# A change to a kernel

A Trainium2 kernel in raw Bass. Each change is traced through the code before it is run; then its result is given, and at the end why.

## The inputs

From the reference program:

~~~python
kernel_name = 'mk_macaron_d1_jaxref_r4_28c420'
~~~

The reference program's inputs, by name, type and shape:

~~~text
L0_attn_x: float32 [1, 4096, 256]
L0_attn_Wk: float32 [256, 256]
L0_attn_Wq: float32 [256, 256]
L0_attn_Wv: float32 [256, 256]
L0_attn_Wo: float32 [256, 256]
L0_attn_bo: float32 [256]
L0_attn_kln_g: float32 [16]
L0_attn_kln_b: float32 [16]
L0_attn_qln_g: float32 [16]
L0_attn_qln_b: float32 [16]
L0_ffn_base_W: float32 [256, 256]
L0_ffn_base_b: float32 [256]
L0_ffn_shared_A: float32 [16, 256]
L0_ffn_shared_B: float32 [256, 16]
L0_ffn_routed_A: float32 [6, 16, 256]
L0_ffn_routed_B: float32 [6, 256, 16]
L0_ffn_router_W: float32 [6, 256]
L0_ffn_router_b: float32 [6]
~~~

## The kernel

This version passes the check below. Parts that the changes do not touch are left out, as marked.

~~~python
import concourse.bass as bass
from concourse import mybir
from contextlib import ExitStack
import math
F32 = mybir.dt.float32
F16 = mybir.dt.float16
BF16 = mybir.dt.bfloat16
I32 = mybir.dt.int32
ALU = mybir.AluOpType
ACTF = mybir.ActivationFunctionType
AX = mybir.AxisListType
T, D = 4096, 256
P = 128
NT = T // P
NH, HS = 16, 16
NE, R = 6, 16
NR = (NE + 1) * R
NA = NR + NE
EPS = 1e-5
CH = 512
NC = T // CH
TC = CH // P
GH = 4
# ... lines 24 to 33 left out
RING = 5
XS = 4
ACC, SIDE = 6, 7
START_BANKS = (7, 5, 4, 3)
NW = 7
# ... lines 39 to 61 left out
UNITS, BATCHES = attention_units()
# ... lines 63 to 83 left out
def prepare(c):
    for k in range(3):
        yield 1.7, "moments1", (c, k)
    for a in range(2):
        yield 0.8, "scale1", (c, a)
# ... lines 89 to 94 stand in the diff
        if n > tiles[0]:
            yield 0.7, "squares", n - 1
        yield 0.3, "square", n
    yield 1.8, "value", (c, 0)
# ... lines 99 to 107 left out
    for stage in ("turnout", "projout"):
# ... lines 109 to 112 left out
def spread(items, first, last):
    items = list(items)
    total = sum(w for w, _, _ in items)
    at, steps = 0.0, {}
    for w, stage, n in items:
        steps.setdefault(first + int(at / total * max(last - first, 1)), []).append((stage, n))
# ... lines 119 to 133 stand in the diff
        for s in steps:
            yield from s.get(k, [])
def schedule():
    yield from startup()
    for stage, n in together(prepare(0), front(0, 0, 1)):
# ... lines 139 to 183 left out
        for stage, n in side[u]:
# ... lines 185 to 195 left out
    for _, stage, n in tail(NC - 1):
        yield stage, n
ORDER = list(schedule())
def general_order(c):
    if c == 0:
        yield from startup()
    else:
        for _, stage, n in front(0, 0, c):
# ... lines 204 to 211 stand in the diff
    if stage == "turnin0":
        return n <= 3
    if stage in ("turn1", "value"):
# ... lines 215 to 219 left out
    def up(self):
        self.n += 1
        return self.sem, 1
    def at(self):
        return self.sem, self.n
class Pass:
    def __init__(self, name, semaphore, order, banks, scalar, x, x_in):
        def s(q):
            return semaphore(f"{name}_{q}")
# ... lines 229 to 235 stand in the diff
        self.sq_ok, self.ss_ok, self.norm_ok, self.high_ok, self.low_ok = (s(q) for q in ("sq_ok", "ss_ok", "norm_ok", "high_ok", "low_ok"))
# ... lines 237 to 250 stand in the diff
def heads(t_):
    return t_.rearrange("p (h c) -> p h c", c=HS)
def build(nc, ap, out, always_general=False):
    ctx = ExitStack()
    with ctx:
        def sb(name, shape, dt=F32):
            return ctx.enter_context(nc.sbuf_tensor(name, shape, dt))
        def semaphore(name):
# ... lines 259 to 264 stand in the diff
        vf = sb("vf", [P, NT, NH, VL])
        ring = sb("ring", [P, RING * 2 * CH])
# ... lines 267 to 273 stand in the diff
        mx = ring[:, GEN0 + 2 * NH:GEN0 + 3 * NH]
        mh = ring[:, GEN0 + 3 * NH:GEN0 + 4 * NH].bitcast(F16)
# ... lines 276 to 285 stand in the diff
        oT = sb("oT", [P, CH])
        att = sb("att", [P, TC, D])
        ones = oT[0:2, 0:CH // 2].bitcast(F16)
        zeros = att[0:2 * NH, :, :].rearrange("p n d -> p (n d)").bitcast(F16)
        ident = sb("ident", [P, P])
        identh = sb("identh", [P, P], F16)
        idents = (ident, identh)
# ... lines 293 to 305 stand in the diff
        gain_rows = sb("gain_rows", [1, 4, HS])
        absg = sb("absg", [P, 4])
        size = sb("size", [P, 2])
        expo = sb("expo", [P, 2], I32)
# ... lines 310 to 316 left out
        lg, ex, fr, fp, rank = ([sb(f"{q}{f}", [P, TC, NE]) for f in range(2)] for q in ("lg", "ex", "fr", "fp", "rank"))
# ... lines 318 to 321 left out
        ss = sb("ss", [P, TC, 2 * NH])
# ... lines 323 to 325 left out
        ps = ctx.enter_context(nc.psum_tensor("ps", [P, 8 * CH], F32))
        def bank(b, n=1):
            return ps[:, b * CH:(b + n) * CH]
# ... lines 329 to 336 stand in the diff
            "gen_in", "gen_mm", "gen_max", "gen_tr", "gen_copy", "gen_out"))
        s_ok, exp_ok, mask_ok, pv, acc_read, bo_ok = (semaphore(q) for q in ("s_ok", "exp_ok", "mask_ok", "pv", "acc_read", "bo_ok"))
        def x_main(c):
            return x_all[:, c % XS, :, :]
        main = Pass("m", semaphore, ORDER, START_BANKS, on_scalar, x_main, lambda c: (x_in[c], 16))
        gen = Pass("g", semaphore, [q for c in range(NC) for q in general_order(c)], (SIDE,), lambda *_: False, lambda c: xg,
# ... lines 343 to 349 stand in the diff
        block = ctx.enter_context(nc.Block())
# ... lines 351 to 357 stand in the diff
            if n >= 1:
                e.wait_ge(K.ss_ok, n)
            if n >= TC and n % TC == 0:
                e.wait_ge(K.high_ok, n)
                e.wait_ge(K.low_ok, n)
            e.wait_ge(*K.done["qk", n])
            e.tensor_tensor(sq[:, :], qn[:, n % TC, :], qn[:, n % TC, :], ALU.mult).then_inc(K.sq_ok, 1)
        def low(e, K, c, b):
            k = TC * c + BLOCKS.index(b)
            e.wait_ge(K.high_ok, k + 1)
            e.tensor_tensor(split[:, 1, b, :], qT[k % 2][:, :], split[:, 0, b, :], ALU.subtract).then_inc(K.low_ok, 1)
        def weight_blocks(k):
# ... lines 370 to 392 stand in the diff
            n0 = c * TC + 2 * a
            return vf[:, n0:n0 + 2, :, 0:HS], bank(b).rearrange("p (n h c) -> p n h c", n=2, c=HS)
        @block.sync
        def _(sp):
            def load_x(c):
                sp.dma_start(x_main(c), x_v[:, c * TC:(c + 1) * TC, :]).then_inc(x_in[c], 16)
            def write_parts(K, c, b):
                k, t = TC * c + BLOCKS.index(b), slice(c * CH, (c + 1) * CH)
                sp.wait_ge(K.low_ok, k + 1)
                sp.dma_start(parts_d[:, b // 2, b % 2 * P:(b % 2 + 1) * P, t].rearrange("s p t -> p s t"), split[:, :, b, :]).then_inc(K.parts_out[b], 16)
                if b >= 2:
                    sp.wait_ge(K.parts_out[b], 16 * (c + 1))
                    rows = parts_d[:, 1, b % 2 * P:(b % 2 + 1) * P, t].rearrange("s (p e d) t -> s e d p t", p=4, e=2)
# ... lines 406 to 408 left out
            def fetch(K, c, g):
# ... lines 410 to 413 left out
                rows = parts_d[:, 0, g * GH * HS:(g + 1) * GH * HS, t].rearrange("s (p e d) t -> s e d p t", p=2, e=2)
                shifts = shift_d[:, g * GH:(g + 1) * GH, t].rearrange("s (p e) t -> e s p t", e=2)
                for e in range(2):
                    for i, s in enumerate(PARTS[0]):
                        sp.dma_start(queries[HR * e + HS * i:HR * e + HS * (i + 1), 2 * g:2 * g + 2, :], rows[s, e]).then_inc(K.q_in[g], 16)
                    sp.dma_start(queries[HR * e + SH:HR * e + SH + 2, 2 * g:2 * g + 2, :], shifts[e]).then_inc(K.q_in[g], 16)
            half = lambda w: w.rearrange("(b p) e -> p b e", p=P)
            load_x(0)
            sp.dma_start(raw_a[0:R, :], ap["shared_A"]).then_inc(W_IN[0], 16)
            sp.dma_start(raw_a[R:NR, :], ap["routed_A"].rearrange("e r d -> (e r) d")).then_inc(W_IN[0], 16)
# ... lines 424 to 436 stand in the diff
                sp.dma_start(keys[HR * e + SH:HR * e + SH + 2, :, :].rearrange("r p (k t) -> r (p k) t", t=CH),
# ... lines 438 to 443 stand in the diff
            value = sp.value_load(flag[0:1, 0:1], min_val=0, max_val=1)
            with sp.If(value == 0):
                sp.wait_ge(shift_in, 32)
                sp.wait_ge(ones_in, 32)
                for c in range(NC):
                    if c >= 1:
                        sp.wait_ge(gen_max, GEN_AT[TC * c])
# ... lines 451 to 480 left out
        def _(pool):
            def select(o, k, pattern, cm, op, fill):
                pool.memset(o, 0.0).then_inc(const, 1)
                pool.wait_ge(const, 2 * k + 1)
                pool.affine_select(out=o, in_=o, compare_op=op, fill=fill, base=0, pattern=pattern,
                                   channel_multiplier=cm).then_inc(const, 1)
            select(ident[:, :], 0, [[-1, P]], 1, ALU.not_equal, 1.0)
            select(identh[:, :], 1, [[-1, P]], 1, ALU.not_equal, 1.0)
# ... lines 489 to 494 stand in the diff
            pool.memset(att[:, :, :], 0.0).then_inc(const, 1)
            pool.memset(vf[:, :, :, HS:HS + 1], 1.0).then_inc(const, 1)
            for stage, n in ORDER:
# ... lines 498 to 509 left out
                elif stage == "mask":
                    tiles = probs[:, n % RING, :].rearrange("p (k t) -> p k t", t=P)
                    pool.wait_ge(exp_ok, n + 1)
                    for part in UNITS[n][3]:
                        m = pool.affine_select(out=tiles[:, part, :], in_=tiles[:, part, :], compare_op=ALU.is_ge, fill=0.0, base=0,
                                               pattern=[[0, len(range(8)[part])], [1, P]], channel_multiplier=-1)
                    m.then_inc(mask_ok, 1)
        @block.scalar
        def _(act):
            half = lambda w: w.rearrange("(b p) r -> p b r", p=P)
            for i, name in enumerate(["qln_g", "qln_b", "kln_g", "kln_b"]):
                act.dma_start(gain_rows[:, i, :], ap[name].rearrange("(a n) -> a n", a=1)).then_inc(rows_in, 16)
# ... lines 522 to 538 stand in the diff
                        act.wait_ge(pv, BATCH_OF[u - RING] + 1)
                    act.wait_ge(s_ok, u + 1)
                    act.activation(probs[:, u % RING, :], bank(2 * (u % SLOTS), 2), ACTF.Exp, bias=0.0, scale=1.0).then_inc(exp_ok, 1)
        @block.vector
        def _(dve):
            def rsqrt_seed(own, y, v, z):
                dve.wait_ge(*own.at())
                dve.tensor_scalar(z.bitcast(I32), v.bitcast(I32), 1, None, ALU.logical_shift_right).then_inc(*own.up())
# ... lines 547 to 576 left out
            def scale(K, ln, c, a):
# ... lines 578 to 582 left out
            def move(K, stage, n):
                dst, src = moved(stage, n, K.bank[stage, n])
                if stage == "value":
# ... lines 586 to 598 stand in the diff
                per_tile = lambda i: r[:, i, :].unsqueeze(2).broadcast_to([P, TC, NE])
                other = e_.unsqueeze(2).broadcast_to([P, TC, NE, NE])
                each = e_.unsqueeze(3).broadcast_to([P, TC, NE, NE])
                coef = [LN2 ** i / math.factorial(i) for i in range(10)]
                dve.wait_ge(*own.at())
                if k == 0:
                    dve.tensor_reduce(r[:, 0, :].unsqueeze(2), l, AX.X, ALU.max).then_inc(*own.up())
                    dve.wait_ge(*own.at())
                    dve.tensor_tensor(l, l, per_tile(0), ALU.subtract).then_inc(*own.up())
# ... lines 608 to 641 left out
                else:
                    dve.tensor_reduce(r[:, 2, :].unsqueeze(2), rank_, AX.X, ALU.add).then_inc(*own.up())
                    dve.wait_ge(*own.at())
                    dve.scalar_tensor_tensor(out=r[:, 3, :], in0=r[:, 1, :], scalar=1e-6, in1=r[:, 2, :], op0=ALU.mult, op1=ALU.add).then_inc(*own.up())
                    dve.wait_ge(*own.at())
                    dve.reciprocal(r[:, 3, :], r[:, 3, :]).then_inc(*own.up())
                    if c >= 1:
                        dve.wait_ge(K.hw_ok[f], 2 * c)
                    dve.wait_ge(*own.at())
                    dve.tensor_tensor(wt[f][:, :, 1:NE + 1], rank_, per_tile(3), ALU.mult).then_inc(K.wt_ok[f], 1)
# ... lines 652 to 670 stand in the diff
            def roots(K, c, k):
# ... lines 672 to 678 stand in the diff
            def norm(K, n):
                q = heads(qn[:, n % TC, :])
                dve.wait_ge(K.sq_ok, n + 1)
                dve.wait_ge(*K.own.at())
                dve.tensor_tensor(q, q, inv[:, n % TC, :].unsqueeze(2).broadcast_to([P, 2 * NH, HS]), ALU.mult).then_inc(K.norm_ok, 1)
            def turn_heads(K, c, b):
# ... lines 685 to 690 left out
                dve.wait_ge(K.ready, K.use["heads", (c, b)])
                g = 2 * (b // 2)
                dve.tensor_scalar(q, bank(K.bank["heads", (c, b)]), scaled[:, g:g + 1], scaled[:, g + 1:g + 2], ALU.mult, ALU.add).then_inc(K.read, 1)
                if c >= 1:
                    dve.wait_ge(K.parts_out[b], 16 * c)
# ... lines 696 to 710 stand in the diff
                    inner(K, int(stage[-1]), n)
                elif stage in ("route0", "route1"):
                    route(K, int(stage[-1]), *n)
                elif stage in ("outer0", "outer1"):
# ... lines 715 to 720 left out
                    norm(K, n)
                elif stage == "heads":
# ... lines 723 to 729 stand in the diff
                                         op0=ALU.mult, op1=ALU.add).then_inc(*own.up())
                dve.wait_ge(*own.at())
                dve.tensor_scalar(size[:, :], size[:, :], 1e-18, 1e18, ALU.max, ALU.min).then_inc(*own.up())
                dve.wait_ge(*own.at())
                dve.tensor_scalar(expo[:, :], size[:, :].bitcast(I32), 23, None, ALU.logical_shift_right).then_inc(*own.up())
# ... lines 735 to 737 left out
                dve.tensor_tensor(size[:, 0:1], size[:, 1:2], size[:, 0:1], ALU.subtract).then_inc(*own.up())
                dve.wait_ge(*own.at())
                dve.tensor_scalar(expo[:, 0:1], size[:, 0:1], 0.5, 127.0, ALU.mult, ALU.add).then_inc(*own.up())
                dve.wait_ge(*own.at())
                dve.tensor_scalar(expo[:, 1:2], expo[:, 0:1], -1.0, 254.0, ALU.mult, ALU.add).then_inc(*own.up())
                dve.wait_ge(*own.at())
                dve.tensor_scalar(size[:, :].bitcast(I32), expo[:, :], 23, None, ALU.logical_shift_left).then_inc(*own.up())
                dve.wait_ge(*own.at())
                for i in range(4):
                    dve.scalar_tensor_tensor(out=scaled[:, i:i + 1], in0=gains[:, i:i + 1], scalar=SCALE, in1=size[:, i // 2:i // 2 + 1],
# ... lines 748 to 753 stand in the diff
            dve.tensor_tensor(gain_rows[:, :, :], gain_rows[:, :, :], gain_rows[:, :, :], ALU.mult).then_inc(*own.up())
            dve.wait_ge(*own.at())
            dve.tensor_reduce(bound[:, 4:8].unsqueeze(2), gain_rows[:, :, :], AX.X, ALU.add).then_inc(*own.up())
            bv = bound[:, :].rearrange("p (k b c) -> p k b c", k=4, c=2)
            dve.wait_ge(bnd_root, 1)
            dve.scalar_tensor_tensor(out=bound[:, 12:14], in0=bv[:, 0, :, 0], scalar=float(HS) ** 0.5, in1=bv[:, 2, :, 1],
                                     op0=ALU.mult, op1=ALU.add).then_inc(*own.up())
            dve.wait_ge(*own.at())
            dve.tensor_tensor(bound[:, 14:15], bound[:, 12:13], bound[:, 13:14], ALU.mult).then_inc(*own.up())
            dve.wait_ge(*own.at())
            dve.tensor_scalar(bound[:, 15:16], bound[:, 14:15], SCALE * SCALE, -1.0 if always_general else SAFE, ALU.mult, ALU.is_le).then_inc(*own.up())
            dve.wait_ge(*own.at())
            dve.tensor_copy(flag[:, :], bound[:, 15:16]).then_inc(*own.up())
            dve.memset(bank(ACC), 0.0).then_inc(zeroed, 1)
            dve.wait_ge(*own.at())
            value = dve.value_load(flag[0:1, 0:1], min_val=0, max_val=1)
            with dve.If(value == 0):
# ... lines 771 to 779 stand in the diff
                        if stage == "weigh0":
                            weigh(dve, gen, 0, n)
                        elif stage == "heads":
                            low(dve, gen, *n)
                    for n in range(TC * c, TC * (c + 1)):
                        dve.wait_ge(*gen.own.at())
                        for i, (h, k, j0) in enumerate(GEN[n]):
                            dve.wait_ge(gen_mm, GEN_AT[n] + i + 1)
                            dve.tensor_reduce(mx2[:, h, k:k + 1], bank(0, 4)[:, 0:min(4 * CH, (n + 1) * P - j0)], AX.X, ALU.max).then_inc(gen_max, 1)
# ... lines 789 to 809 left out
            for stage, n in ORDER:
# ... lines 811 to 817 left out
                elif stage == "divide":
                    g = n % NG
                    tiles = bank(main.bank["divide", n]).rearrange("p (n q c) -> p n q c", n=TC, q=GH)
                    dve.wait_ge(main.ready, main.use["divide", n])
                    dve.reciprocal(den[:, :, :], tiles[:, :, :, HS]).then_inc(*main.own.up())
                    dve.wait_ge(*main.own.at())
                    dve.tensor_tensor(att[:, :, g * GH * HS:(g + 1) * GH * HS].rearrange("p n (q c) -> p n q c", q=GH), tiles[:, :, :, 0:HS],
                                      den[:, :, :].unsqueeze(3).broadcast_to([P, TC, GH, HS]), ALU.mult).then_inc(main.read, 1)
                elif stage == "projout":
                    c, a = n
# ... lines 828 to 834 stand in the diff
                return pe.matmul(o, lhsT, rhs, start=start, stop=stop, skip_group_check=True)
            def side_bank(K, key):
# ... lines 837 to 849 stand in the diff
                b = side_bank(K, key)
                pe.wait_ge(const, NCONST)
# ... lines 852 to 855 left out
                m.then_inc(K.ready, 1)
            def inner(K, f, c):
                key = (f"inner{f}", c)
                b = side_bank(K, key)
                pe.wait_ge(K.w_ok, 1)
                for a in range(2):
# ... lines 862 to 868 stand in the diff
                b = side_bank(K, key)
                pe.wait_ge(K.hw_ok[f], 2 * (c + 1))
                for i in range(TC):
                    m = pe.transpose(b[0:NR + 1, i * P:(i + 1) * P], h4[f][:, i, :], ident[:, :])
                m.then_inc(K.ready, 1)
            def outer(K, f, c, a):
# ... lines 875 to 897 stand in the diff
                pe.wait_ge(K.w_ok, 6)
                for i in range(2):
# ... lines 900 to 906 stand in the diff
                pe.wait_ge(K.norm_ok, TC * (c + 1))
                for i in range(TC):
                    m = pe.transpose(o[:, i * P:(i + 1) * P], qn[:, i, b * P:(b + 1) * P], ident[:, :])
                m.then_inc(K.ready, 1)
# ... lines 911 to 916 stand in the diff
                    turn(K, 1, *n)
                elif stage == "inner0":
# ... lines 919 to 961 left out
            def scores(u):
                c, g, blocks, _ = UNITS[u]
# ... lines 964 to 979 left out
            def values(b):
                c, g, units, masked, first, last = BATCHES[b]
# ... lines 982 to 992 left out
                blocks = sorted([(q0, h % GH, h, j, w, u, bk, col) for u in units for h, j, q0, w, bk, col in UNITS[u][2]])
# ... lines 994 to 998 left out
            for stage, n in ORDER:
# ... lines 1000 to 1010 left out
                elif stage == "turnout":
                    c, a = n
                    b = side_bank(main, (stage, n))
                    pe.wait_ge(*main.done["divide", NG * c + NG - 1])
# ... lines 1015 to 1017 left out
                    m.then_inc(main.ready, 1)
                elif stage == "projout":
                    c, a = n
                    b = side_bank(main, (stage, n))
# ... lines 1022 to 1029 stand in the diff
                elif stage == "inner1":
                    inner(main, 1, n)
                elif stage == "turnin1":
# ... lines 1033 to 1056 left out
~~~

## The check

Each version is built for the chip and then run in the instruction-level simulator with its race detector on. The run must end, and the outputs must be finite and agree with the reference within bounds. A version can fail by a data race, a semaphore race, a deadlock, NaN or inf, wrong values, a read of memory that it has not written, or a refusal by the build. The simulator fills memory that was never written with NaN and refuses most reads of bytes that still belong to an earlier tile.

## Change 1, to the kernel above

~~~diff
--- before.py
+++ after.py
@@ -89,6 +89,8 @@
     for a in range(2):
         yield 1.5, "turn1", (c, a)
     yield 0, "addbo", c
+    if c == 0:
+        yield 0, "balance", 0
     tiles = range(TC * c, TC * (c + 1))
     for n in tiles:
         yield 1.8, "qk", n
@@ -119,15 +121,11 @@
         at += w
     return steps
 def startup():
-    yield "weight", 0
-    yield "balance", 0
-    after = {("turn0", (0, 0)): [1, 2], ("inner0", 0): [3, 4], ("route0", (0, 2)): [5, 6]}
+    after = {("scale0", (0, 1)): [("sizes", 0)], ("turn0", (0, 1)): [("weight", 0)], ("route0", (0, 5)): [("weight", 1), ("weight", 2)],
+             ("turnin0", 0): [("sizes", 1)], ("outer0", (0, 1)): [("weight", 3), ("weight", 4), ("weight", 5), ("weight", 6)]}
     for _, stage, n in front(0, 0, 0):
         yield stage, n
-        for k in after.get((stage, n), []):
-            yield "weight", k
-        if (stage, n) == ("turnin0", 0):
-            yield "centre", 0
+        yield from after.get((stage, n), [])
 def together(*lists):
     steps = [spread(items, 0, 400) for items in lists]
     for k in range(401):
@@ -204,8 +202,9 @@
             yield stage, n
     for _, stage, n in prepare(c):
         yield stage, n
-BANK_STAGES = ("turn0", "turn1", "turn2", "inner0", "inner1", "turnin0", "turnin1", "outer0", "outer1", "qk", "value", "heads",
+BANK_STAGES = ("sizes", "turn0", "turn1", "turn2", "inner0", "inner1", "turnin0", "turnin1", "outer0", "outer1", "qk", "value", "heads",
                "divide", "turnout", "projout")
+SPLIT_STAGES = ("turn0", "turn1", "turn2", "turnin0", "turnin1", "turnout")
 def on_scalar(stage, n):
     if stage == "turn0":
         return n[0] <= 3
@@ -229,7 +228,8 @@
         self.x, self.x_in = x, x_in
         self.ready, self.read, self.read_act = s("ready"), s("read"), s("read_act")
         self.own = Step(s("own"))
-        self.w_turned, self.w_ok, self.centred = s("w_turned"), s("w_ok"), s("centred")
+        self.w_turned, self.w_high, self.w_ok, self.sid_ok = s("w_turned"), s("w_high"), s("w_ok"), s("sid_ok")
+        self.high_act = s("high_act")
         self.xn_ok = [s(f"xn_ok{i}") for i in range(3)]
         self.wt_ok = [s(f"wt_ok{i}") for i in range(2)]
         self.hw_ok = [s(f"hw_ok{i}") for i in range(2)]
@@ -237,14 +237,17 @@
         self.parts_out = [s(f"parts_out{b}") for b in range(4)]
         self.k_in = [[s(f"k_in{c}_{i}") for i in range(2)] for c in range(NC)]
         self.q_in = [s(f"q_in{g}") for g in range(NG)]
-        self.use, self.bank, self.done, self.last, self.scalar = {}, {}, {}, {}, scalar
+        self.use, self.bank, self.done, self.last, self.scalar, self.high = {}, {}, {}, {}, scalar, {}
         held, count, rotate = {}, {self.read: 0, self.read_act: 0}, True
         for stage, n in order:
             rotate = rotate and stage != "scores"
             if stage in BANK_STAGES:
                 i = len(self.use)
                 b = banks[i % len(banks)] if rotate else SIDE
-                reader = self.read_act if scalar(stage, n) else self.read
+                parts = stage in SPLIT_STAGES
+                if parts and scalar(stage, n):
+                    self.high[stage, n] = (self.high_act, len(self.high) + 1)
+                reader = self.read_act if scalar(stage, n) and not parts else self.read
                 count[reader] += 1
                 self.use[stage, n], self.bank[stage, n], self.last[stage, n] = i + 1, b, held.get(b)
                 self.done[stage, n] = held[b] = (reader, count[reader])
@@ -259,6 +262,7 @@
             return ctx.enter_context(nc.semaphore(name))
         parts_d = nc.dram_tensor("parts_d", [2, 2, NH * HS, T], F16, kind="Internal").ap()
         shift_d = nc.dram_tensor("shift_d", [2, NH, T], F16, kind="Internal").ap()
+        gains_d = nc.dram_tensor("gains_d", [4, P], F32, kind="Internal").ap()
         x_all = sb("x", [P, XS, TC, D])
         keys = sb("keys", [P, NH // 2, T], F16)
         queries = sb("queries", [P, NH // 2, CH], F16)
@@ -267,7 +271,7 @@
         probs = ring[:, :].rearrange("p (s c) -> p s c", s=RING)
         wraw = ring[:, 0:NW * 2 * D].rearrange("p (s a d) -> p s a d", s=NW, a=2)
         raw_a = wraw[:, 0, 0, :]
-        raw_b = wraw[:, 2, :, 0:NR]
+        raw_b = wraw[:, 2, :, 0:NR + 1]
         xg = ring[:, NW * 2 * D:(NW + 2) * 2 * D].rearrange("p (n d) -> p n d", n=TC)
         GEN0 = (NW + 2) * 2 * D
         mx2 = ring[:, GEN0:GEN0 + 2 * NH].rearrange("p (h k) -> p h k", h=NH)
@@ -276,10 +280,13 @@
         mT = ring[0:2 * NH, GEN0 + 4 * NH:GEN0 + 4 * NH + P // 2].bitcast(F16)
         area = [sb("area0", [P, 2 * CH]), sb("area1", [P, 4 * CH]), sb("area2", [P, 2 * CH])]
         xn = [q[:, 0:TC * D].rearrange("p (n d) -> p n d", n=TC) for q in area]
-        hT = [area[q][0:NR + 1, 0:CH] for q in (0, 2)]
+        hT = [area[q][0:NR + 1, 0:CH].bitcast(F16).rearrange("p (s t) -> p s t", s=2) for q in (0, 2)]
         h4 = [area[q][:, CH:CH + TC * (NR + 1)].rearrange("p (n c) -> p n c", n=TC) for q in (0, 2)]
         qn = area[1][:, :].rearrange("p (n c) -> p n c", n=TC)
-        xnT = [sb(f"xnT{i}", [P, 2, CH]) for i in range(3)]
+        xnT = [sb(f"xnT{i}", [P, 2, 2, CH], F16) for i in range(3)]
+        turners = xnT[2][:, :, :, :].rearrange("p s a t -> p (s a t)").bitcast(F32).rearrange("p (k c) -> p k c", c=P)
+        ones_sq = turners[:, NW, :]
+        centring = area[2][:, 0:P]
         sq = sb("sq", [P, CH])
         qT = (sq, sb("qT", [P, CH]))
         split = sb("split", [P, 2, 4, CH], F16)
@@ -293,13 +300,19 @@
         identb = sb("identb", [P, P], BF16)
         maskN = sb("maskN", [P, P], BF16)
         tri = sb("tri", [P, NE, NE], BF16)
-        baseT = sb("baseT", [P, 2, D])
-        aT = sb("aT", [P, 2, NA])
-        bT = sb("bT", [NR + 1, D])
-        qkT = sb("qkT", [P, 2, 2 * D])
-        vT = sb("vT", [P, 2, D])
-        woT = sb("woT", [P, 2, D])
-        wmean = sb("wmean", [P, 2, 2 * NH])
+        baseT = sb("baseT", [P, 2, 2, D], F16)
+        aT = sb("aT", [P, 2, 2, NA], F16)
+        bT = sb("bT", [NR + 1, 2, D], F16)
+        qkT = sb("qkT", [P, 2, 2, 2 * D], F16)
+        vT = sb("vT", [P, 2, 2, D], F16)
+        woT = sb("woT", [P, 2, 2, D], F16)
+        sums = sb("sums", [P, 8])
+        wf = sb("wf", [P, 4])
+        wi = sb("wi", [P, 4], I32)
+        wx = sb("wx", [P, 8])
+        wxi = sb("wxi", [P, 8], I32)
+        power = [sb(f"power{i}", [P, 8]) for i in range(2)]
+        epsq = sb("epsq", [P, 2])
         rb = sb("rb", [P, NE])
         bo = sb("bo", [P, D])
         gains = sb("gains", [P, 4])
@@ -329,8 +342,9 @@
         x_in = [semaphore(f"x_in{c}") for c in range(NC)]
         out_done = [semaphore(f"out_done{c}") for c in range(NC)]
         W_IN = [semaphore(f"w_in{k}") for k in range(NW)]
-        W_NEED = [48, 16, 16 * (NE + 1), 16, 16, 16, 16]
-        gains_in, rows_in, vec_in, bias_in = (semaphore(q) for q in ("gains_in", "rows_in", "vec_in", "bias_in"))
+        W_NEED = [48, 16, 16 * (NE + 3), 16, 16, 16, 16]
+        gains_in, rows_in, vec_in, gains_out = (semaphore(q) for q in ("gains_in", "rows_in", "vec_in", "gains_out"))
+        sums_zero, sums_ok = semaphore("sums_zero"), semaphore("sums_ok")
         ones_in, shift_in = semaphore("ones_in"), semaphore("shift_in")
         const, zeroed, bnd, bnd_root = (semaphore(q) for q in ("const", "zeroed", "bnd", "bnd_root"))
         gen_in, gen_mm, gen_max, gen_tr, gen_copy, gen_out = (semaphore(q) for q in (
@@ -343,7 +357,7 @@
                    lambda c: (gen_in, 16 * (c + 1)))
         out_v = out[0].rearrange("(n p) d -> p n d", p=P)
         x_v = ap["x"][0].rearrange("(n p) d -> p n d", p=P)
-        NCONST = 15
+        NCONST = 23
         gen_parts = {}
         GEN = {n: [(h, k, j0) for h in range(NH) for k, j0 in enumerate(range(0, (n + 1) * P, 4 * CH))] for n in range(NT)}
         GEN_AT = [sum(len(GEN[m]) for m in range(n)) for n in range(NT + 1)]
@@ -351,7 +365,7 @@
         def weigh(e, K, f, c):
             e.wait_ge(K.wt_ok[f], c + 1)
             e.wait_ge(*K.done[f"inner{f}", c])
-            e.memset(h4[f][:, :, NR:NR + 1], 1.0).then_inc(K.hw_ok[f], 1)
+            e.tensor_copy(h4[f][:, :, NR:NR + 1], power[0][:, 6:7].unsqueeze(1).broadcast_to([P, TC, 1])).then_inc(K.hw_ok[f], 1)
             e.tensor_tensor(h4[f][:, :, 0:NR].rearrange("p n (e r) -> p n e r", r=R), h4[f][:, :, 0:NR].rearrange("p n (e r) -> p n e r", r=R),
                             wt[f][:, :, :].unsqueeze(3).broadcast_to([P, TC, NE + 1, R]), ALU.mult).then_inc(K.hw_ok[f], 1)
         def square(e, K, n):
@@ -370,23 +384,23 @@
             if k == 0:
                 return [(raw_a[0:NA, ib * P:(ib + 1) * P], NA, P, ib * NA) for ib in range(2)]
             if k == 2:
-                return [(raw_b[:, ob, :], P, NR, ob * P) for ob in range(2)]
+                return [(raw_b[:, ob, :], P, NR + 1, ob * P) for ob in range(2)]
             return [(wraw[:, k, ob, ib * P:(ib + 1) * P], P, P, ib * D + ob * P) for ib in range(2) for ob in range(2)]
-        def weight_target(k):
+        def weight_target(k, part):
             b = bank(k % 3)
             if k == 0:
-                return aT[:, :, :], b[:, 0:2 * NA].rearrange("p (a c) -> p a c", a=2)
+                return aT[:, part, :, :], b[:, 0:2 * NA].rearrange("p (a c) -> p a c", a=2)
             if k == 2:
-                return bT[0:NR, :], b[0:NR, 0:D]
-            dst = {1: baseT[:, :, :], 3: qkT[:, :, 0:D], 4: qkT[:, :, D:2 * D], 5: vT[:, :, :], 6: woT[:, :, :]}[k]
+                return bT[0:NR + 1, part, :], b[0:NR + 1, 0:D]
+            dst = {1: baseT[:, part, :, :], 3: qkT[:, part, :, 0:D], 4: qkT[:, part, :, D:2 * D], 5: vT[:, part, :, :], 6: woT[:, part, :, :]}[k]
             return dst, b.rearrange("p (a c) -> p a c", a=2)
-        def moved(stage, n, b):
+        def moved(stage, n, b, part=0):
             if stage in ("turn0", "turn1", "turn2", "turnout"):
                 c, a = n
                 i = {"turn0": 0, "turn1": 1, "turn2": 2, "turnout": 2}[stage]
-                return xnT[i][:, :, a * D:(a + 1) * D], bank(b).rearrange("p (b t) -> p b t", b=2)
+                return xnT[i][:, part, :, a * D:(a + 1) * D], bank(b).rearrange("p (b t) -> p b t", b=2)
             if stage in ("turnin0", "turnin1"):
-                return hT[int(stage[-1])], bank(b)[0:NR + 1, :]
+                return hT[int(stage[-1])][:, part, :], bank(b)[0:NR + 1, :]
             if stage == "qk":
                 return qn[:, n % TC, :], bank(b)
             c, a = n
@@ -424,13 +438,11 @@
             sp.dma_start(raw_a[NR:NA, :], ap["router_W"]).then_inc(W_IN[0], 16)
             sp.dma_start(wraw[:, 1, :, :], half(ap["base_W"])).then_inc(W_IN[1], 16)
             sp.dma_start(rb[:, :], ap["router_b"].partition_broadcast(P)).then_inc(vec_in, 16)
-            sp.dma_start(bT[NR:NR + 1, :], ap["base_b"].rearrange("(a n) -> a n", a=1)).then_inc(bias_in, 16)
             for k, name in ((3, "Wq"), (4, "Wk"), (5, "Wv"), (6, "Wo")):
                 sp.dma_start(wraw[:, k, :, :], half(ap[name])).then_inc(W_IN[k], 16)
             load_x(1)
             for i, name in enumerate(["qln_g", "qln_b", "kln_g", "kln_b"]):
-                for h in range(P // HS):
-                    sp.dma_start(gains[h * HS:(h + 1) * HS, i:i + 1], ap[name].rearrange("(a n) -> a n", n=1)).then_inc(gains_in, 16)
+                sp.dma_start(gains_d[i].rearrange("(h n) -> h n", n=HS), ap[name].partition_broadcast(P // HS)).then_inc(gains_out, 16)
             sp.dma_start(bo[:, :], ap["bo"].partition_broadcast(P)).then_inc(vec_in, 16)
             sp.wait_ge(const, NCONST)
             for e in range(2):
@@ -438,6 +450,9 @@
                              ones.unsqueeze(1).broadcast_to([2, NH // 2 * NC, CH])).then_inc(ones_in, 16)
             for i in range(2):
                 sp.dma_start(shift_d.rearrange("r h t -> (r h) t")[:, i * T // 2:(i + 1) * T // 2], zeros).then_inc(shift_in, 16)
+            sp.wait_ge(gains_out, 64)
+            for i in range(4):
+                sp.dma_start(gains[:, i:i + 1], gains_d[i].rearrange("(a n) -> a n", n=1)).then_inc(gains_in, 16)
             load_x(2)
             load_x(3)
             sp.wait_ge(bnd, FLAG_STEPS)
@@ -489,6 +504,18 @@
             select(identb[:, :], 2, [[-1, P]], 1, ALU.not_equal, 1.0)
             select(maskN[:, :], 3, [[-1, P]], 1, ALU.is_ge, NEG)
             select(tri[:, :, :], 4, [[-1, NE], [1, NE]], 0, ALU.is_ge, 1.0)
+            pool.memset(ones_sq, 1.0).then_inc(const, 1)
+            pool.memset(centring, -1.0 / HS).then_inc(const, 1)
+            per_head = centring.rearrange("p (h c) -> p h c", c=HS)
+            pool.wait_ge(const, 12)
+            pool.affine_select(out=per_head, in_=per_head, compare_op=ALU.is_ge, fill=0.0, base=0, pattern=[[-HS, P // HS], [0, HS]],
+                               channel_multiplier=1).then_inc(const, 1)
+            pool.wait_ge(const, 13)
+            pool.affine_select(out=per_head, in_=per_head, compare_op=ALU.is_ge, fill=0.0, base=HS - 1, pattern=[[HS, P // HS], [0, HS]],
+                               channel_multiplier=-1).then_inc(const, 1)
+            pool.wait_ge(const, 14)
+            pool.affine_select(out=centring, in_=centring, compare_op=ALU.not_equal, fill=1.0 - 1.0 / HS, base=0, pattern=[[-1, P]],
+                               channel_multiplier=1).then_inc(const, 1)
             for f in range(2):
                 pool.memset(wt[f][:, :, 0:1], 1.0).then_inc(const, 1)
             pool.memset(oT[0:2, 0:CH // 2].bitcast(F16), SHIFT).then_inc(const, 1)
@@ -522,17 +549,28 @@
             act.dma_start(raw_b[:, :, 0:R], half(ap["shared_B"])).then_inc(W_IN[2], 16)
             for e_ in range(NE):
                 act.dma_start(raw_b[:, :, R + e_ * R:R + (e_ + 1) * R], half(ap["routed_B"][e_])).then_inc(W_IN[2], 16)
+            for b in range(2):
+                act.dma_start(raw_b[:, b, NR:NR + 1], ap["base_b"][b * P:(b + 1) * P].rearrange("(a n) -> a n", n=1)).then_inc(W_IN[2], 16)
             act.wait_ge(bnd, 3)
             act.activation(bound[:, 8:12], bound[:, 4:8], ACTF.Sqrt, bias=0.0, scale=1.0).then_inc(bnd_root, 1)
+            act.wait_ge(sums_zero, 1)
+            for k in range(NW):
+                raw = raw_a[0:NA, :] if k == 0 else raw_b if k == 2 else wraw[:, k, :, :]
+                rows = NA if k == 0 else P
+                col = k if k < 3 else k + 1
+                scrap = sq[0:rows, 0:D] if k == 0 else sq[:, 0:2 * (NR + 1)].rearrange("p (a c) -> p a c", a=2) if k == 2 else sq[:, :].rearrange("p (a c) -> p a c", a=2)
+                act.wait_ge(W_IN[k], W_NEED[k])
+                act.activation(scrap, raw, ACTF.Square, bias=0.0, scale=1.0, accum_out=sums[0:rows, col:col + 1]).then_inc(sums_ok, 1)
             for stage, n in ORDER:
                 if stage == "weight":
-                    dst, src = weight_target(n)
+                    dst, src = weight_target(n, 0)
                     act.wait_ge(main.w_turned, n + 1)
-                    act.activation(dst, src, ACTF.Copy).then_inc(main.w_ok, 1)
+                    act.activation(dst, src, ACTF.Copy).then_inc(main.w_high, 1)
                 elif stage in BANK_STAGES and on_scalar(stage, n):
                     act.wait_ge(main.ready, main.use[stage, n])
                     dst, src = moved(stage, n, main.bank[stage, n])
-                    act.activation(dst, src, ACTF.Copy).then_inc(main.read_act, 1)
+                    m = act.activation(dst, src, ACTF.Copy)
+                    m.then_inc(main.high_act if stage in SPLIT_STAGES else main.read_act, 1)
                 elif stage == "exp":
                     u = n
                     if u >= RING:
@@ -586,13 +624,72 @@
                     dve.wait_ge(const, NCONST)
                 dve.wait_ge(K.ready, K.use[stage, n])
                 dve.tensor_copy(dst, src).then_inc(K.read, 1)
+            def move_parts(K, stage, n):
+                high, src = moved(stage, n, K.bank[stage, n])
+                low = moved(stage, n, K.bank[stage, n], 1)[0]
+                if K.scalar(stage, n):
+                    dve.wait_ge(*K.high[stage, n])
+                else:
+                    dve.wait_ge(K.ready, K.use[stage, n])
+                    dve.tensor_copy(high, src).then_inc(*K.own.up())
+                    dve.wait_ge(*K.own.at())
+                dve.tensor_tensor(low, src, high, ALU.subtract).then_inc(K.read, 1)
+            def sizes(K, s):
+                own, key = K.own, ("sizes", s)
+                dve.wait_ge(K.ready, K.use[key])
+                dve.tensor_scalar(wf[:, :], bank(K.bank[key])[:, 0:4], 1e-30, 1e30, ALU.max, ALU.min).then_inc(K.read, 1)
+                dve.wait_ge(*K.done[key])
+                dve.tensor_scalar(wi[:, :], wf[:, :].bitcast(I32), 23, None, ALU.logical_shift_right).then_inc(*own.up())
+                dve.wait_ge(*own.at())
+                dve.tensor_copy(wf[:, :], wi[:, :]).then_inc(*own.up())
+                dve.wait_ge(*own.at())
+                dve.tensor_scalar(wi[:, :], wf[:, :], -0.5, 71.5, ALU.mult, ALU.add).then_inc(*own.up())
+                dve.wait_ge(*own.at())
+                dve.tensor_copy(wf[:, :], wi[:, :]).then_inc(*own.up())
+                dve.wait_ge(*own.at())
+                col = lambda t_, i: t_[:, i:i + 1]
+                if s == 0:
+                    dve.tensor_tensor(col(wx, 7), col(wf, 1), col(wf, 2), ALU.subtract).then_inc(*own.up())
+                    dve.tensor_copy(wx[:, 0:3:2], wf[:, 0:3:2]).then_inc(*own.up())
+                    dve.tensor_scalar(col(wx, 4), col(wf, 0), -1.0, None, ALU.mult).then_inc(*own.up())
+                    dve.wait_ge(*own.at())
+                    dve.tensor_scalar(col(wx, 7), col(wx, 7), 6.0, 12.0, ALU.add, ALU.min).then_inc(*own.up())
+                    dve.wait_ge(*own.at())
+                    dve.scalar_tensor_tensor(out=col(wx, 6), in0=col(wf, 0), scalar=2.0, in1=col(wx, 7), op0=ALU.add, op1=ALU.min).then_inc(*own.up())
+                    dve.wait_ge(*own.at())
+                    dve.tensor_tensor(col(wx, 1), col(wx, 6), col(wf, 2), ALU.add).then_inc(*own.up())
+                    dve.tensor_tensor(col(wx, 3), col(wx, 6), col(wf, 0), ALU.subtract).then_inc(*own.up())
+                    dve.wait_ge(*own.at())
+                    dve.tensor_scalar(col(wx, 5), col(wx, 1), -1.0, -1.0, ALU.mult, ALU.add).then_inc(*own.up())
+                else:
+                    dve.tensor_copy(wx[:, 0:4], wf[:, :]).then_inc(*own.up())
+                    dve.tensor_scalar(wx[:, 4:6], wf[:, 0:2], 2.0, None, ALU.mult).then_inc(*own.up())
+                    dve.scalar_tensor_tensor(out=col(wx, 6), in0=col(wf, 2), scalar=-1.0, in1=col(wf, 3), op0=ALU.mult, op1=ALU.subtract).then_inc(*own.up())
+                dve.wait_ge(*own.at())
+                dve.tensor_scalar(wx[:, :], wx[:, :], -126.0, 126.0, ALU.max, ALU.min).then_inc(*own.up())
+                dve.wait_ge(*own.at())
+                dve.tensor_scalar(wxi[:, :], wx[:, :], 127.0, None, ALU.add).then_inc(*own.up())
+                dve.wait_ge(*own.at())
+                dve.tensor_scalar(power[s][:, :].bitcast(I32), wxi[:, :], 23, None, ALU.logical_shift_left).then_inc(*own.up())
+                dve.wait_ge(const, NCONST)
+                dve.wait_ge(*own.at())
+                for i in range(3 if s == 0 else 4):
+                    square_ = centring if s == 1 and i < 2 else ident[:, :]
+                    dve.tensor_scalar(turners[:, 3 * s + i, :], square_, col(power[s], i), None, ALU.mult).then_inc(K.sid_ok, 1)
+                if s == 1:
+                    dve.tensor_scalar(epsq[:, :], power[1][:, 4:6], EPS, None, ALU.mult).then_inc(*own.up())
+            def weight_low(K, k):
+                high, src = weight_target(k, 0)
+                dve.wait_ge(K.w_high, k + 1)
+                dve.tensor_tensor(weight_target(k, 1)[0], src, high, ALU.subtract).then_inc(K.w_ok, 1)
             def inner(K, f, c):
                 key = (f"inner{f}", c)
                 tiles = bank(K.bank[key])[:, 0:TC * NA].rearrange("p (n c) -> p n c", n=TC)
                 dve.wait_ge(vec_in, 32)
                 dve.wait_ge(K.ready, K.use[key])
-                dve.tensor_tensor(lg[f][:, :, :], tiles[:, :, NR:NA], rb[:, :].unsqueeze(1).broadcast_to([P, TC, NE]), ALU.add).then_inc(*K.own.up())
-                dve.tensor_copy(h4[f][:, :, 0:NR], tiles[:, :, 0:NR]).then_inc(K.read, 1)
+                dve.scalar_tensor_tensor(out=lg[f][:, :, :], in0=tiles[:, :, NR:NA], scalar=power[0][:, 4:5],
+                                         in1=rb[:, :].unsqueeze(1).broadcast_to([P, TC, NE]), op0=ALU.mult, op1=ALU.add).then_inc(*K.own.up())
+                dve.tensor_scalar(h4[f][:, :, 0:NR], tiles[:, :, 0:NR], power[0][:, 3:4], None, ALU.mult).then_inc(K.read, 1)
             def route(K, f, c, k):
                 own, l, e_, ip_, fp_, fr_ = K.own, lg[f][:, :, :], ex[f][:, :, :], ip[f][:, :, :], fp[f][:, :, :], fr[f][:, :, :]
                 gt_, eq_, rank_, r = gt[f][:, :, :, :], eq[f][:, :, :, :], rank[f][:, :, :], r3[f]
@@ -652,19 +749,8 @@
             def outer(K, f, c, a):
                 key, x = (f"outer{f}", (c, a)), K.x(c)[:, 2 * a:2 * a + 2, :]
                 dve.wait_ge(K.ready, K.use[key])
-                dve.scalar_tensor_tensor(out=x, in0=bank(K.bank[key]).rearrange("p (n d) -> p n d", n=2), scalar=0.5, in1=x,
+                dve.scalar_tensor_tensor(out=x, in0=bank(K.bank[key]).rearrange("p (n d) -> p n d", n=2), scalar=power[0][:, 5:6], in1=x,
                                          op0=ALU.mult, op1=ALU.add).then_inc(K.read, 1)
-            def centre(K):
-                def per_head(w):
-                    return w.rearrange("p a (h c) -> p a h c", c=HS)
-                dve.wait_ge(K.w_ok, 5)
-                dve.tensor_reduce(wmean[:, :, :].unsqueeze(3), per_head(qkT[:, :, :]), AX.X, ALU.add).then_inc(*K.own.up())
-                dve.wait_ge(*K.own.at())
-                dve.tensor_scalar(wmean[:, :, :], wmean[:, :, :], 1.0 / HS, None, ALU.mult).then_inc(*K.own.up())
-                dve.wait_ge(*K.own.at())
-                for ib in range(2):
-                    dve.tensor_tensor(heads(qkT[:, ib, :]), heads(qkT[:, ib, :]),
-                                      wmean[:, ib, :].unsqueeze(2).broadcast_to([P, 2 * NH, HS]), ALU.subtract).then_inc(K.centred, 1)
             def sum_squares(K, n):
                 dve.wait_ge(K.sq_ok, n + 1)
                 dve.tensor_reduce(ss[:, n % TC, :].unsqueeze(2), heads(sq[:, :]), AX.X, ALU.add).then_inc(K.ss_ok, 1)
@@ -672,7 +758,9 @@
                 v, y, z = (t_[:, :, :].rearrange("p n h -> p (n h)") for t_ in (ss, inv, tmp))
                 if k == 0:
                     dve.wait_ge(K.ss_ok, TC * (c + 1))
-                    dve.tensor_scalar(v, v, 1.0 / HS, EPS, ALU.mult, ALU.add).then_inc(*K.own.up())
+                    for i in range(2):
+                        part = ss[:, :, i * NH:(i + 1) * NH]
+                        dve.tensor_scalar(part, part, 1.0 / HS, epsq[:, i:i + 1], ALU.mult, ALU.add).then_inc(*K.own.up())
                     rsqrt_seed(K.own, y, v, z)
                 else:
                     rsqrt_steps(K.own, y, v, z, k)
@@ -696,15 +784,19 @@
                 dve.wait_ge(*K.done["heads", (c, b)])
                 dve.tensor_copy(split[:, 0, b, :], q).then_inc(K.high_ok, 1)
             def front_and_heads(K, stage, n):
-                if stage == "centre":
-                    centre(K)
-                elif stage == "balance":
+                if stage == "balance":
                     balance(K)
+                elif stage == "sizes":
+                    sizes(K, n)
+                elif stage == "weight":
+                    weight_low(K, n)
                 elif stage in ("moments0", "moments1", "moments2"):
                     moments(K, int(stage[-1]), *n)
                 elif stage in ("scale0", "scale1", "scale2"):
                     scale(K, int(stage[-1]), *n)
-                elif stage in ("turn0", "turn1", "turn2", "turnin0", "turnin1", "turnout", "qk", "value"):
+                elif stage in SPLIT_STAGES:
+                    move_parts(K, stage, n)
+                elif stage in ("qk", "value"):
                     if not K.scalar(stage, n):
                         move(K, stage, n)
                 elif stage in ("inner0", "inner1"):
@@ -723,7 +815,7 @@
                     turn_heads(K, *n)
             def balance(K):
                 own = K.own
-                dve.wait_ge(gains_in, 16 * 4 * P // HS)
+                dve.wait_ge(gains_in, 64)
                 dve.scalar_tensor_tensor(out=absg[:, :], in0=gains[:, :], scalar=-1.0, in1=gains[:, :], op0=ALU.mult, op1=ALU.max).then_inc(*own.up())
                 dve.wait_ge(*own.at())
                 dve.scalar_tensor_tensor(out=size[:, :], in0=absg[:, 0::2], scalar=float(HS) ** 0.5, in1=absg[:, 1::2],
@@ -748,6 +840,7 @@
                                              op0=ALU.mult, op1=ALU.mult).then_inc(*own.up())
                 K.balanced = own.at()
             own = Step(bnd)
+            dve.memset(sums[:, :], 0.0).then_inc(sums_zero, 1)
             dve.wait_ge(rows_in, 64)
             dve.tensor_reduce(bound[:, 0:4].unsqueeze(2), gain_rows[:, :, :], AX.X, ALU.max, apply_absolute_value=True).then_inc(*own.up())
             dve.wait_ge(*own.at())
@@ -771,9 +864,9 @@
                 for c in range(NC):
                     for stage, n in general_order(c):
                         if stage == "weight":
-                            dst, src = weight_target(n)
+                            dst, src = weight_target(n, 0)
                             dve.wait_ge(gen.w_turned, n + 1)
-                            dve.tensor_copy(dst, src).then_inc(gen.w_ok, 1)
+                            dve.tensor_copy(dst, src).then_inc(gen.w_high, 1)
                         elif stage == "square":
                             square(dve, gen, n)
                         front_and_heads(gen, stage, n)
@@ -828,7 +921,8 @@
                     x = x_main(c)[:, 2 * a:2 * a + 2, :]
                     dve.wait_ge(bo_ok, c + 1)
                     dve.wait_ge(main.ready, main.use[stage, n])
-                    dve.tensor_tensor(x, bank(main.bank[stage, n]).rearrange("p (n d) -> p n d", n=2), x, ALU.add).then_inc(main.read, 1)
+                    dve.scalar_tensor_tensor(out=x, in0=bank(main.bank[stage, n]).rearrange("p (n d) -> p n d", n=2), scalar=power[1][:, 6:7], in1=x,
+                                             op0=ALU.mult, op1=ALU.add).then_inc(main.read, 1)
         @block.tensor
         def _(pe):
             def mm(o, lhsT, rhs, start, stop):
@@ -837,13 +931,24 @@
                 if K.last[key]:
                     pe.wait_ge(*K.last[key])
                 return bank(K.bank[key])
+            def mm_parts(o, lhsT, rhs, start, stop):
+                mm(o, lhsT(0), rhs(0), start, False)
+                mm(o, lhsT(0), rhs(1), False, False)
+                return mm(o, lhsT(1), rhs(0), False, stop)
+            def sizes(K, s):
+                key = ("sizes", s)
+                b = side_bank(K, key)
+                pe.wait_ge(const, NCONST)
+                pe.wait_ge(sums_ok, 3 if s == 0 else NW)
+                mm(b[:, 0:4], ones_sq, sums[:, 4 * s:4 * s + 4], True, True).then_inc(K.ready, 1)
             def weight(K, k):
                 if k >= 3:
                     pe.wait_ge(K.w_ok, k - 2)
-                pe.wait_ge(const, NCONST)
+                pe.wait_ge(K.sid_ok, k + 1)
                 pe.wait_ge(W_IN[k], W_NEED[k])
-                for src, rows, cols, at in weight_blocks(k):
-                    m = pe.transpose(bank(k % 3)[0:cols, at:at + rows], src, ident[0:rows, 0:rows])
+                blocks = weight_blocks(k)
+                for i, (src, rows, cols, at) in enumerate(blocks):
+                    m = mm(bank(k % 3)[0:cols, at:at + rows], src, turners[0:rows, k, 0:rows], i == 0, i == len(blocks) - 1)
                 m.then_inc(K.w_turned, 1)
             def turn(K, ln, c, a):
                 key = (f"turn{ln}", (c, a))
@@ -862,7 +967,8 @@
                     pe.wait_ge(*K.done[f"turn{2 * f}", (c, a)])
                 for i in range(TC):
                     for ib in range(2):
-                        m = mm(b[:, i * NA:(i + 1) * NA], xnT[2 * f][:, ib, i * P:(i + 1) * P], aT[:, ib, :], i == 0 and ib == 0, i == TC - 1 and ib == 1)
+                        m = mm_parts(b[:, i * NA:(i + 1) * NA], lambda s: xnT[2 * f][:, s, ib, i * P:(i + 1) * P], lambda s: aT[:, s, ib, :],
+                                     i == 0 and ib == 0, i == TC - 1 and ib == 1)
                 m.then_inc(K.ready, 1)
             def turn_inner(K, f, c):
                 key = (f"turnin{f}", c)
@@ -875,23 +981,22 @@
                 key = (f"outer{f}", (c, a))
                 b = side_bank(K, key)
                 pe.wait_ge(K.w_ok, 3)
-                pe.wait_ge(bias_in, 16)
                 pe.wait_ge(*K.done[f"turnin{f}", c])
                 for i in range(2):
                     t = slice((2 * a + i) * P, (2 * a + i + 1) * P)
                     o = b[:, i * D:(i + 1) * D]
-                    mm(o, xnT[2 * f][:, 0, t], baseT[:, 0, :], i == 0, False)
-                    mm(o, xnT[2 * f][:, 1, t], baseT[:, 1, :], False, False)
-                    m = mm(o, hT[f][:, t], bT[:, :], False, i == 1)
+                    for ib in range(2):
+                        mm_parts(o, lambda s: xnT[2 * f][:, s, ib, t], lambda s: baseT[:, s, ib, :], i == 0 and ib == 0, False)
+                    m = mm_parts(o, lambda s: hT[f][:, s, t], lambda s: bT[:, s, :], False, i == 1)
                 m.then_inc(K.ready, 1)
             def project(K, n):
                 c, t = n // TC, slice(n % TC * P, (n % TC + 1) * P)
                 b = side_bank(K, ("qk", n))
-                pe.wait_ge(K.centred, 2)
+                pe.wait_ge(K.w_ok, 5)
                 for i in range(2):
                     pe.wait_ge(*K.done["turn1", (c, i)])
                 for ib in range(2):
-                    m = mm(b, xnT[1][:, ib, t], qkT[:, ib, :], ib == 0, ib == 1)
+                    m = mm_parts(b, lambda s: xnT[1][:, s, ib, t], lambda s: qkT[:, s, ib, :], ib == 0, ib == 1)
                 m.then_inc(K.ready, 1)
             def value(K, c, a):
                 b = side_bank(K, ("value", (c, a)))
@@ -900,7 +1005,8 @@
                     pe.wait_ge(*K.done["turn1", (c, i)])
                 for i in range(2):
                     for ib in range(2):
-                        m = mm(b[:, i * D:(i + 1) * D], xnT[1][:, ib, (2 * a + i) * P:(2 * a + i + 1) * P], vT[:, ib, :], i == 0 and ib == 0, i == 1 and ib == 1)
+                        m = mm_parts(b[:, i * D:(i + 1) * D], lambda s: xnT[1][:, s, ib, (2 * a + i) * P:(2 * a + i + 1) * P],
+                                     lambda s: vT[:, s, ib, :], i == 0 and ib == 0, i == 1 and ib == 1)
                 m.then_inc(K.ready, 1)
             def turn_heads(K, c, b):
                 o = side_bank(K, ("heads", (c, b)))
@@ -911,6 +1017,8 @@
             def front_and_heads(K, stage, n):
                 if stage == "weight":
                     weight(K, n)
+                elif stage == "sizes":
+                    sizes(K, n)
                 elif stage == "turn0":
                     turn(K, 0, *n)
                 elif stage == "turn1":
@@ -1022,8 +1130,8 @@
                     pe.wait_ge(*main.done["turnout", n])
                     for i in range(2):
                         for ib in range(2):
-                            m = mm(b[:, i * D:(i + 1) * D], xnT[2][:, ib, (2 * a + i) * P:(2 * a + i + 1) * P], woT[:, ib, :],
-                                   i == 0 and ib == 0, i == 1 and ib == 1)
+                            m = mm_parts(b[:, i * D:(i + 1) * D], lambda s: xnT[2][:, s, ib, (2 * a + i) * P:(2 * a + i + 1) * P],
+                                         lambda s: woT[:, s, ib, :], i == 0 and ib == 0, i == 1 and ib == 1)
                     m.then_inc(main.ready, 1)
                 elif stage == "turn2":
                     turn(main, 2, *n)
~~~

### Trace

1. Hunks in order.
- `prepare` gains `"balance"` for c == 0. `startup` reorders `weight` and adds `sizes`; `centre` goes.
- `BANK_STAGES` gains `sizes`; `SPLIT_STAGES` is new.
- `Pass` gains `w_high`, `sid_ok`, `high_act` and the `high` map. Split stages drained by ACT count on `high_act`, and their bank release is always `read`.
- `gains_d` is a new DRAM tensor. `raw_b` is one column wider.
- `hT`, `xnT` and the weights become fp16 high/low pairs. `turners` and `ones_sq` alias `xnT[2]`; `centring` aliases `area[2]`.
- New small tiles `sums`, `wf`, `wi`, `wx`, `wxi`, `power`, `epsq`; `wmean` goes.
- `W_NEED[2]` becomes 16 * 9, `gains_out`, `sums_zero` and `sums_ok` are new, and `NCONST` goes from 15 to 23.
- `weigh`, `weight_target` and `moved` take parts or scales, and `weight_blocks` one more column.
- SP: gains travel through DRAM; the `base_b` row load goes.
- Pool: two memsets and three selects are added.
- ACT: `base_b` columns, seven Square sums, new copy semaphores.
- DVE: `move_parts`, `sizes`, `weight_low`, scaled drains; `centre` removed.
- PE: `mm_parts`, `sizes`, weight turning by matmul.

2. Is the space still there? The weights hold the same bytes: `qkT` was 2 * 512 * 4 = 4096, now 2 * 2 * 512 * 2 = 4096; `bT` was 1024 and stays 1024. `xnT` stays 4096 each. The new tiles take 32 + 16 + 16 + 32 + 32 + 64 + 8 = 200 bytes, while `wmean` gives back 2 * 32 * 4 = 256. Nothing grows. `turners` has 4096 / 512 = 8 blocks of 128 fp32, and indices 0 to 6 plus `NW` = 7 fit exactly.

3. Does `W_NEED[2]` match? One `shared_B`, six `routed_B` and two `base_b` DMAs make 9 * 16 = 144, equal to `16 * (NE + 3)`. Each increments by 16 and the wait is for the whole sum, so it matches. The gains: four DMAs into `gains_d` give 64, and `sp.wait_ge(gains_out, 64)` stands before the four reads. The Trainium skill's DMA page says a dependent DMA must wait for the completion semaphore of the earlier one; it does. `gains_in` then reaches 64, which `balance` awaits.

4. Are `sums` written before PE reads them? DVE memsets all eight columns, ACT waits `sums_zero`, then writes columns 0, 1, 2, 4, 5, 6, 7. `sizes(0)` reads columns 0:4 after `sums_ok` 3, and column 3 holds zero. `sizes(1)` reads 4:8 after 7. For k = 0 only rows 0:118 are written and the rest hold zero. The scrap writes all land in `sq` on one in-order queue and nobody reads the scrap.

5. Does every wait on `const` have its increments? This constant moved by 8, so the increments are counted. The waits that the hunks show include `sp.wait_ge(const, NCONST)`, `pe.wait_ge(const, NCONST)` in `sizes`, and `dve.wait_ge(const, NCONST)` before the turners.
Pool in issue order:
- `select(ident)`, `select(identh)`, `select(identb)`, `select(maskN)`, `select(tri)`: two increments each, giving 10.
- `pool.memset(ones_sq, 1.0)`: 11.
- `pool.memset(centring, -1.0 / HS)`: 12. Then `pool.wait_ge(const, 12)` passes.
- First affine_select on `per_head`: 13; the wait for 13 passes.
- Second: 14; the wait for 14 passes.
- Third, on `centring`: 15.
- `for f in range(2)` memsets of `wt`: 17.
- `oT` memset: 18.
- `att` memset: 19.
- `vf` memset: 20.
The total is 20. `NCONST` is 23.

6. Could the count be off by a hidden line? The old kernel is the test: 10 + 2 + 1 + 1 + 1 = 15, which is exactly the old `NCONST`. The Pool hunk header, 6 lines to 18, agrees with the 12 printed additions, and of these five carry `then_inc(const, 1)`. The waits at 12, 13 and 14 also agree with 10 before them. No other hunk contains an increment of `const`; the left-out lines are unchanged. So the semaphore ends at 20 and three increments do not exist.

7. What does the shortage stop? PE reaches `("sizes", 0)` in `startup`, right after `("scale0", (0, 1))`, and stays at `pe.wait_ge(const, 23)`. Hence `ready` is never raised for that stage, and DVE in `sizes` stays at `dve.wait_ge(K.ready, K.use[key])`. SP stays at `sp.wait_ge(const, NCONST)` before the ones and shift DMAs, so `load_x(2)` and the `bnd` wait behind it never issue. ACT finishes the seven Square sums, then waits on `main.ready` or `w_high`'s source `w_turned`. No engine adds to `const` afterwards in any printed line. No schedule avoids it.

8. Could something fail sooner? The race side before that point: `ones_sq` and `centring` are written by Pool, and PE and DVE read them only behind `const`. The selects on `centring` are separated by waits 12, 13 and 14. Pool's memset of `ones_sq` needs no earlier owner, since nothing has yet used `xnT[2]`. ACT's scrap in `sq` meets no other writer, because `square` needs `done["qk", n]`, which comes later.

9. Operand rules: `move_parts` reads one PSUM tensor (`src`) and one SBUF tensor (`high`), so the PSUM page's limit of one PSUM input per VectorE instruction is kept. ACT writes `sums` and `sq`, both SBUF. `mm_parts` pairs fp16 with fp16, and `sizes` pairs fp32 with fp32. `hT` at 512 fp32 columns bitcasts to 1024 fp16, split as 2 x 512. No refusal is visible.

10. Weighing: the data paths traced (space, `W_NEED`, `sums`, gains) close. The `const` wait of 23 against 20 increments does not, and it is met on the first PE bank stage after the opening, on every schedule. The forecast is a hang, with PE, DVE and SP stopped before any output is written.

Verdict before the run: it deadlocks (chance of passing: 4 in 100).

### Result

The version failed with a data race.

~~~text
RaceCondition: Single-core race (core 0)
WRITE(sq) without proper synchronization with prior op WRITE(sq) which is Activation instruction #15, but this WRITE is only synchronized with Activation instructions through #0.
Prior Instruction I-1926 : ACT Activation wait:S[w_in0]>=48 out=[dt.float32@sq_set:[[512, 118], [1, 256]], dt.float32@sums_set:[[8, 118], [1, 1]]] in=[dt.float32@ring_set:[[5120, 118], [1, 256]], 0, 1, 0] func=ActivationFunctionType.Square  update:S[sums_ok]++1
Current Instruction I-1928 : ACT Activation wait:S[w_in1]>=16 out=[dt.float32@sq_set:[[512, 128], [1, 512]], dt.float32@sums_set+1:[[8, 128], [1, 1]]] in=[dt.float32@ring_set+512:[[5120, 128], [1, 512]], 0, 1, 0] func=ActivationFunctionType.Square  update:S[sums_ok]++1
~~~

## Trying a fix

The message sets I-1928, the Square for k = 1 writing 512 columns of `sq`, against I-1926, the Square for k = 0 writing 256 columns on 118 partitions. I-1928 waits only for `w_in1` >= 16, a DMA count, so nothing says that I-1926 has finished. The new loop gives all seven scraps that same start; step 4's in-order queue is not a wait. Each Square already raises `sums_ok`, so a wait for k before round k orders every pair without more SBUF. The search for other unmet ordering also reaches `const`: the printed Pool lines give 10 + 2 + 3 + 2 + 1 + 1 + 1 = 20 increments, as steps 5 and 6 count, while `NCONST` is 23. That wait would hang next, so the constant has to be 20.

~~~diff
--- before.py
+++ after.py
@@ -358,5 +358,5 @@
         out_v = out[0].rearrange("(n p) d -> p n d", p=P)
         x_v = ap["x"][0].rearrange("(n p) d -> p n d", p=P)
-        NCONST = 23
+        NCONST = 20
         gen_parts = {}
         GEN = {n: [(h, k, j0) for h in range(NH) for k, j0 in enumerate(range(0, (n + 1) * P, 4 * CH))] for n in range(NT)}
@@ -560,4 +560,6 @@
                 col = k if k < 3 else k + 1
                 scrap = sq[0:rows, 0:D] if k == 0 else sq[:, 0:2 * (NR + 1)].rearrange("p (a c) -> p a c", a=2) if k == 2 else sq[:, :].rearrange("p (a c) -> p a c", a=2)
+                if k >= 1:
+                    act.wait_ge(sums_ok, k)
                 act.wait_ge(W_IN[k], W_NEED[k])
                 act.activation(scrap, raw, ACTF.Square, bias=0.0, scale=1.0, accum_out=sums[0:rows, col:col + 1]).then_inc(sums_ok, 1)
~~~

Before round k exactly k increments of `sums_ok` have been issued, so each wait is met and each scrap write follows the previous one; PE's counts 3 and NW stay right. `NCONST` now equals the increments that Pool makes, so the hang of step 7 goes too. No space is added. The risk is a further fault behind these two, in the split drains, the exponent scaling or a left-out line, since the run stopped at the seventh-part mark of the opening. Chance of passing: 77 in 100.

The patched version passed the check.

The run confirms that the race is gone and that no further fault shows; it was not made on a chip. The two hunks were tested only together. The waits only order writes of bytes that nobody reads; of the two faults, the one that a chip would meet is the count of 23. The waits on `sums_ok` give up the overlap of successive Squares, and 20 matches the printed increments of `const`. The forecast's "seventh-part mark of the opening" has no basis: the reported write was the second of seven Squares.

## Why change 1 failed

The deciding rule comes from the message: for this race detector a later ScalarE write to the same bytes must be ordered by a wait or an explicit drain after the earlier ScalarE instruction's completion, and queue order does not count. Before the change this loop did not exist, and `square` waited on `ss_ok` before it wrote `sq` again.

The second fault has its own rule: a wait for a count above all the increments that are ever made cannot pass.

On a chip this overlap should do no harm (not run). No printed line reads the scrap, and the sums go to different columns of `sums`. The ScalarE queue is strict FIFO by the Trainium skill's PSUM page. Here either order leaves dead bytes.

The trace in hindsight. Step 4 went wrong: "The scrap writes all land in `sq` on one in-order queue and nobody reads the scrap." It took issue order for completion order and let dead values excuse overlapping writes, though the check has a race detector. Step 8 repeated the miss by looking for "no other writer" of `sq` outside the loop, never inside it. Step 7 then assumed that "ACT finishes the seven Square sums". Step 10 listed `sums` among the data paths that close and forecast only the hang, so the verdict named a deadlock where the check reported a race.

The count in steps 5 and 6 holds, and the patched version has 20 in `NCONST`. The hang itself was not run, because the race was reported first. Step 7 may also name too late a stop: `turn` on PE has its own `pe.wait_ge(const, NCONST)`, and the order that `front` yields is left out, so whether a `turn0` stalls there before `sizes` is not shown.

To carry over. When a change adds a loop of ACT instructions with a throwaway output, compare each output with the one before it: under this race detector, reuse of the same scratch bytes needs a wait or an explicit drain that orders it after the previous instruction's completion, even if nobody reads them. Finding one certain hang does not show that it is met first.
